# A change to a kernel

A Trainium2 kernel in Tile for eight cores. Each change is traced through the code before it is run; then its result is given, and at the end why.

## The inputs

From the reference program:

~~~python
kernel_name = 'mk_cond_seq_d2_seqx_r2_e56039'
~~~

The reference program's inputs, by name, type and shape, before any split over the cores:

~~~text
x: bfloat16 [8, 1024, 512]
cond_1024: bfloat16 [8, 512]
L0_cond_Wqkv: bfloat16 [512, 1536]
L0_cond_bqkv: bfloat16 [1536]
L0_cond_Wproj: bfloat16 [512, 512]
L0_cond_bproj: bfloat16 [512]
L0_cond_W1: bfloat16 [512, 2048]
L0_cond_b1: bfloat16 [2048]
L0_cond_W2: bfloat16 [2048, 512]
L0_cond_b2: bfloat16 [512]
L0_cond_Wt: bfloat16 [512, 3072]
L0_cond_bt: bfloat16 [3072]
L0_cond_g1: bfloat16 [512]
L0_cond_be1: bfloat16 [512]
L0_cond_g2: bfloat16 [512]
L0_cond_be2: bfloat16 [512]
L1_cond_w_proj: bfloat16 [1024, 512]
L1_cond_b_proj: bfloat16 [1024]
L1_cond_rms_weight: bfloat16 [512]
~~~

## The kernel

This version passes the check below. Parts that the changes do not touch are left out, as marked.

~~~python
from collections import deque
import concourse.bass as bass
from concourse import mybir
from concourse.masks import make_identity
BF = mybir.dt.bfloat16
F32 = mybir.dt.float32
ALU = mybir.AluOpType
ACT = mybir.ActivationFunctionType
AX = mybir.AxisListType
CHUNKS = [(0, 256), (256, 256), (512, 128), (640, 128), (768, 128), (896, 128)]
SPLIT = 33
LIGHT = 34
MAGIC = 12582912.0
EPS_Q = 1e-5
def input_shard_spec():
    return {
        "x": (("core_a", "core_b", "hbm"), None, None),
        "cond_1024": (("core_a", "core_b", "hbm"), None),
    }
def kernel(tc, ins, outs):
    nc = tc.nc
    out = outs[0]
# ... lines 23 to 26 left out
    PE, SC, DV = mybir.EngineType.PE, mybir.EngineType.Activation, mybir.EngineType.DVE
    from contextlib import ExitStack
    es = ExitStack()
    with es:
        P = es.enter_context(tc.sbuf_pool(name="const", bufs=1))
# ... lines 32 to 34 left out
        U = es.enter_context(tc.sbuf_pool(name="union", bufs=1))
        DR = es.enter_context(tc.tile_pool(name="rows_d", bufs=1, space=bass.MemoryType.DRAM))
        KB = 1024
        O_WT, O_WQKV, O_HT, O_XB, O_XN, O_WPJ, O_WL = 0, 24 * KB, 36 * KB, 44 * KB, 52 * KB, 56 * KB, 60 * KB
        O_WQ = 68 * KB
        O_PT = 70 * KB
        def pt_tile():
            return U.tile([128, 2, 512], BF, name="pt", tag="pt", bufs=10, offset=O_PT)
        ps_s = es.enter_context(tc.psum_pool(name="ps_s", bufs=3))
        ps_o = es.enter_context(tc.psum_pool(name="ps_o", bufs=1))
        ps_d = es.enter_context(tc.psum_pool(name="ps_d", bufs=1))
        def stile():
            return ps_s.tile([128, 2, 512], F32, name="s", tag="s")
        rowc = P.tile([4, 128], BF, name="rowc")
        rows = P.tile([44, 128], BF, name="rows")
        rows2 = P.tile([36, 128], BF, name="rows2")
        R = {}
        def ld_rows(eng, tile_, base, name, ap, off, n):
            eng.dma_start(
                out=tile_[off : off + n, :], in_=ap.rearrange("(a p) -> a p", p=128)
            )
            R[name] = base + off
        xb = U.tile([128, 8, 512], BF, name="xb", offset=O_XB)
        x_t = x_d.rearrange("(t p) f -> p t f", p=128)
        wt = U.tile([128, 4, 3072], BF, name="wt", offset=O_WT)
        wt_t = g("Wt").rearrange("(k p) n -> p k n", p=128)
        wqkv = U.tile([128, 4, 1536], BF, name="wqkv", offset=O_WQKV)
# ... lines 62 to 68 left out
        def ld_qk(c0):
            for o in (c0, 512 + c0):
                nc.sync.dma_start(out=wqkv[:, :, o : o + 256], in_=wqkv_t[:, :, o : o + 256])
        ld_qk(0)
        nc.sync.dma_start(out=wqkv[:, :, 1024:1536], in_=wqkv_t[:, :, 1024:1536])
        nc.sync.dma_start(out=xb[:, 4:6, :], in_=x_t[:, 4:6, :])
        nc.sync.dma_start(out=xb[:, 6:8, :], in_=x_t[:, 6:8, :])
        ld_qk(256)
        ld_rows(nc.sync, rows2, 48, "g2", g("g2"), 0, 4)
        ld_rows(nc.sync, rows2, 48, "be2", g("be2"), 4, 4)
        ld_rows(nc.sync, rows2, 48, "b1", g("b1"), 8, 16)
        ld_rows(nc.sync, rows2, 48, "bp1", l1("b_proj"), 24, 8)
        ld_rows(nc.sync, rows2, 48, "rmsw", l1("rms_weight"), 32, 4)
        nc.sync.dma_start(out=wt[:, :, 1024:2048], in_=wt_t[:, :, 1024:2048])
        nc.sync.dma_start(out=wt[:, :, 2048:3072], in_=wt_t[:, :, 2048:3072])
        wpj = U.tile([128, 4, 512], BF, name="wpj", offset=O_WPJ)
        nc.sync.dma_start(out=wpj[:], in_=g("Wproj").rearrange("(k p) n -> p k n", p=128))
        bcs = P.tile([128, 5, 512], BF, name="bcs")
        for i, ap in enumerate(
            [g("bt")[1024:1536], g("bt")[2560:3072], g("bproj"), g("b2"), c_d[0]]
        ):
            nc.sync.dma_start(out=bcs[:, i, :], in_=ap[0:512].partition_broadcast(128))
        wl = U.tile([128, 8, 512], BF, name="wl", offset=O_WL)
        nc.sync.dma_start(out=wl[:], in_=l1("w_proj").rearrange("(a p) n -> p a n", p=128))
        w1 = P.tile([128, 4, 2048], BF, name="w1")
        nc.sync.dma_start(out=w1[:], in_=g("W1").rearrange("(k p) n -> p k n", p=128))
        w2 = P.tile([128, 16, 512], BF, name="w2")
        nc.sync.dma_start(out=w2[:], in_=g("W2").rearrange("(k p) n -> p k n", p=128))
        idb = P.tile([128, 128], BF, name="idb")
        make_identity(nc, idb[:])
        ld_rows(nc.gpsimd, rows, 4, "g1", g("g1"), 24, 4)
        ld_rows(nc.gpsimd, rows, 4, "be1", g("be1"), 28, 4)
        mhalf = P.tile([128, 8], F32, name="mhalf")
        nc.vector.memset(mhalf[:], -0.5)
        onesf = P.tile([128, 128], F32, name="onesf")
        nc.vector.memset(onesf[:], 1.0)
        vaug = P.tile([128, 8, 16, 33], BF, name="vaug")
        nc.vector.memset(vaug[:, :, :, 32:33], 1.0)
        with tc.manual_schedule(engines={PE, SC, DV}):
            cols = P.tile([128, 48], F32, name="cols")
            cols2 = P.tile([128, 36], F32, name="cols2")
            warm = U.tile([128, 512], BF, name="warm", offset=O_WQ)
            nc.vector.memset(warm[:], 0.0)
            wps_ = stile()
            def warmup(n):
                for _ in range(n):
                    nc.tensor.matmul(wps_[:, 0, :], warm[:, 0:128], warm[:], start=True, stop=True)
            mv0 = sm.tile([128, 4, 2], F32, name="mv0")
            def bn0(t):
                st = sm.tile([128, 6], F32, name="st", tag="st")
                nc.vector.bn_stats(st[:], xb[:, t, :])
                nc.vector.bn_aggr(mv0[:, t, :], st[:])
            ve0 = sm.tile([128, 4], F32, name="ve0")
            rs0 = sm.tile([128, 4], F32, name="rs0")
            def pow0(o):
                nc.vector.tensor_scalar(
                    ve0[:, o : o + 2], mv0[:, o : o + 2, 1], 1e-5, None, op0=ALU.add
                )
                nc.gpsimd.tensor_tensor(
                    rs0[:, o : o + 2], ve0[:, o : o + 2], mhalf[:, 0:2], op=ALU.pow
                )
            warmup(6)
            bn0(0)
            bn0(1)
            pow0(0)
            tps = stile()
            rps = tps[:, 0, :].bitcast(BF)
            nc.tensor.transpose(rps[:, 0:4], rowc[:, :], idb[0:4, 0:4])
            bn0(2)
            nc.vector.tensor_copy(cols[:, 0:4], rps[:, 0:4])
            bn0(3)
            def col(n, i=0, m=1):
                r = R[n] + i
                return cols[:, r : r + m] if r < 48 else cols2[:, r - 48 : r - 48 + m]
            th = sm.tile([128, 4], F32, name="th")
            nc.scalar.activation(th[:], col("c", 0, 4), ACT.Tanh, scale=0.5)
            sc1 = sm.tile([128, 4], F32, name="sc1")
            nc.vector.tensor_scalar(sc1[:], th[:], 0.5, 0.5, op0=ALU.mult, op1=ALU.add)
            sc = P.tile([128, 4], BF, name="sc")
            nc.vector.tensor_tensor(sc[:], sc1[:], col("c", 0, 4), op=ALU.mult)
            scb = U.tile([128, 4, 128], BF, name="scb", offset=O_WQ + KB)
            pow0(2)
            warmup(2)
            nc.tensor.transpose(rps[:, 4:48], rows[:, :], idb[0:44, 0:44])
            warmup(6)
            def tp_cols(ps, js):
                for n, j in enumerate(js):
                    for k in range(4):
                        nc.tensor.matmul(
                            ps[:, n : n + 1],
                            wt[:, k, j * 128 : (j + 1) * 128],
                            sc[:, k : k + 1],
                            start=(k == 0),
                            stop=(k == 3),
                        )
            def mod_pre(j0, nm):
                if nm in bt1s:
                    return bt1s[nm]
                bt1 = P.tile([128, 4], F32, name="bt1" + nm)
                nc.vector.tensor_scalar(bt1[:], col("bt", j0 + 4, 4), 1.0, None, op0=ALU.add)
                bt1s[nm] = bt1
                return bt1
            bt1s = {}
            def mod_coef(ps, j0, gn, bn, nm):
                bt1 = mod_pre(j0, nm)
                s1 = sm.tile([128, 4], F32, name="s1" + nm)
                nc.vector.tensor_tensor(s1[:], ps[:, 4:8], bt1[:], op=ALU.add)
                sh = sm.tile([128, 4], F32, name="sh" + nm)
                nc.vector.tensor_tensor(sh[:], ps[:, 0:4], col("bt", j0, 4), op=ALU.add)
                a = P.tile([128, 4], F32, name="a" + nm)
                nc.vector.tensor_tensor(a[:], s1[:], col(gn, 0, 4), op=ALU.mult)
                b = P.tile([128, 4], F32, name="b" + nm)
                nc.vector.tensor_tensor(b[:], s1[:], col(bn, 0, 4), op=ALU.mult)
                nc.vector.tensor_tensor(b[:], b[:], sh[:], op=ALU.add)
                return a, b
            tp1 = stile()[:, 0, :]
            tp_cols(tp1, range(0, 8))
            tail_mode = [False]
            def ln_stats(srcs, nm):
                n = len(srcs)
                mv = sm.tile([128, 4, 2], F32, name="mv" + nm, tag="mv")
                for i, s in enumerate(srcs):
                    st = sm.tile([128, 6], F32, name="st", tag="st")
                    nc.vector.bn_stats(st[:], s)
                    nc.vector.bn_aggr(mv[:, i, :], st[:])
                ve = sm.tile([128, 4], F32, name="ve" + nm, tag="ve")
                nc.vector.tensor_scalar(ve[:, 0:n], mv[:, 0:n, 1], 1e-5, None, op0=ALU.add)
                rs = sm.tile([128, 4], F32, name="rs" + nm, tag="rs")
                nc.gpsimd.tensor_tensor(rs[:, 0:n], ve[:, 0:n], mhalf[:, 0:n], op=ALU.pow)
                return mv, rs
            hT = U.tile([128, 4, 1024], BF, name="hT", offset=O_HT)
            qT = [P.tile([128, 1024], BF, name=f"qT{j}") for j in range(4)]
            kT = [P.tile([128, 1024], BF, name=f"kT{j}") for j in range(4)]
            xns = {}
            def ln1_norm(G, pr):
                if pr == 0:
                    xns[G] = U.tile([128, 4, 512], BF, name=f"xn{G}", offset=O_XN)
                xn = xns[G]
                ts = [4 * G + 2 * pr, 4 * G + 2 * pr + 1]
                if G == 0:
                    mv, rs = mv0, rs0
                else:
                    mv, rs = ln_stats([xb[:, t, :] for t in ts], f"g{G}{pr}")
                o = 2 * pr if G == 0 else 0
                for i, t in enumerate(ts):
                    nc.vector.tensor_scalar(
                        xn[:, 2 * pr + i, :], xb[:, t, :], mv[:, o + i, 0:1], rs[:, o + i : o + i + 1],
                        op0=ALU.subtract, op1=ALU.mult,
                    )
            def ln1_tr2(G):
                xn = xns[G]
                pb = stile()[:].rearrange("p a b -> p (a b)").bitcast(BF)
                for k in range(4):
                    for i in range(4):
                        nc.tensor.transpose(
                            pb[:, k * 512 + i * 128 : k * 512 + (i + 1) * 128],
                            xn[:, i, k * 128 : (k + 1) * 128], idb[:],
                        )
                def ev():
                    for k in range(4):
                        dst = hT[:, k, G * 512 : (G + 1) * 512]
                        src = pb[:, k * 512 : (k + 1) * 512]
                        if k % 2 == 0:
                            nc.vector.tensor_scalar(
                                dst, src, a1[:, k : k + 1], b1m[:, k : k + 1],
                                op0=ALU.mult, op1=ALU.add,
                            )
                        else:
                            nc.scalar.activation(
                                dst, src, ACT.Identity,
                                bias=b1m[:, k : k + 1], scale=a1[:, k : k + 1],
                            )
                return ev
            def ln1_tr(G):
                xn = xns[G]
                for kp in range(2):
                    s = stile()
                    for kk in range(2):
                        pb = s[:, kk, :].bitcast(BF)
                        for i in range(4):
                            nc.tensor.transpose(
                                pb[:, i * 128 : (i + 1) * 128],
                                xn[:, i, (kp * 2 + kk) * 128 : (kp * 2 + kk + 1) * 128], idb[:],
                            )
                    for kk in range(2):
                        k = kp * 2 + kk
                        pb = s[:, kk, :].bitcast(BF)
                        dst = hT[:, k, G * 512 : (G + 1) * 512]
                        if kk == 0:
                            nc.vector.tensor_scalar(
                                dst, pb[:, 0:512], a1[:, k : k + 1], b1m[:, k : k + 1],
                                op0=ALU.mult, op1=ALU.add,
                            )
                        else:
                            nc.scalar.activation(
                                dst, pb[:, 0:512], ACT.Identity,
                                bias=b1m[:, k : k + 1], scale=a1[:, k : k + 1],
                            )
            def dps():
                return ps_d.tile([128, 512], F32, name="d", tag="d")
            def qk_mm(ps, ft, G):
                for k in range(4):
                    nc.tensor.matmul(
                        ps, wqkv[:, k, ft * 128 : (ft + 1) * 128],
                        hT[:, k, G * 512 : (G + 1) * 512], start=(k == 0), stop=(k == 3),
                    )
            def qk_ev(dst, ps, ft, G, act=False):
                if act:
                    nc.scalar.activation(
                        dst[:, G * 512 : (G + 1) * 512], ps, ACT.Identity, bias=col("bqkv", ft)
                    )
                else:
                    nc.vector.tensor_scalar(
                        dst[:, G * 512 : (G + 1) * 512], ps, col("bqkv", ft), None, op0=ALU.add
                    )
            def qk_proj(dst, ft, G):
                ps = dps()[:]
                qk_mm(ps, ft, G)
                qk_ev(dst, ps, ft, G)
            def qk_pair(j, G, act=False):
                s = stile()
                qk_mm(s[:, 0, :], 4 + j, G)
                qk_mm(s[:, 1, :], j, G)
                qk_ev(kT[j], s[:, 0, :], 4 + j, G)
                qk_ev(qT[j], s[:, 1, :], j, G, act)
            def qk_pair_post(j, G, qact):
                s = stile()
                qk_mm(s[:, 0, :], 4 + j, G)
                qk_mm(s[:, 1, :], j, G)
                def ev():
                    qk_ev(kT[j], s[:, 0, :], 4 + j, G, True)
                    qk_ev(qT[j], s[:, 1, :], j, G, qact)
                return ev
            def v_mm(ps, t):
                for k in range(4):
                    nc.tensor.matmul(
                        ps, hT[:, k, t * 128 : (t + 1) * 128], wqkv[:, k, 1024:1536],
                        start=(k == 0), stop=(k == 3),
                    )
            def v_ev(ps, t):
                nc.vector.tensor_copy(
                    vaug[:, t, :, 0:32], ps.rearrange("p (h d) -> p h d", d=32)
                )
            def v_proj(t):
                ps = dps()[:]
                v_mm(ps, t)
                v_ev(ps, t)
            def v_pair(t):
                s = stile()
                for i in range(2):
                    v_mm(s[:, i, :], t + i)
                for i in range(2):
                    v_ev(s[:, i, :], t + i)
            ln1_norm(0, 0)
            nc.vector.tensor_copy(cols[:, 4:48], rps[:, 4:48])
            mod_pre(0, "m1")
            ln1_norm(0, 1)
            a1, b1m = mod_coef(tp1, 0, "g1", "be1", "m1")
            ln1_tr(0)
            qk_pair(0, 0, act=True)
            nc.vector.tensor_copy(scb[:], sc[:].unsqueeze(2).to_broadcast([128, 4, 128]))
            ln1_norm(1, 0)
            ln1_norm(1, 1)
        with tc.manual_schedule(engines={PE, SC}):
            xr = P.tile([128, 8, 512], F32, name="xr")
            rw = P.tile([128, 2, 512], F32, name="rw")
            wrow, srow = (rw[:, i, :] for i in range(2))
            gb = P.tile([128, 2, 512], BF, name="gb")
            gate1, gate2 = (gb[:, i, :] for i in range(2))
            r1 = P.tile([128, 2, 512], BF, name="r1")
            wps = P.tile([128, 4, 512], BF, name="wps")
            b1c = P.tile([128, 16], F32, name="b1c")
            w2s = w2
            a2b = {}
            def f_rows2():
                ps = dps()
                pb = ps[:].bitcast(BF)
                nc.tensor.transpose(pb[:, 0:36], rows2[0:36, :], idb[0:36, 0:36])
                nc.vector.tensor_copy(cols2[:], pb[:, 0:36])
            def f_mod2():
                ps = dps()
                tp_cols(ps, range(12, 20))
                a2, b2 = mod_coef(ps, 12, "g2", "be2", "m2")
                b2b = P.tile([128, 4], BF, name="b2b")
                nc.vector.tensor_copy(b2b[:], b2[:])
                a2b["a2"], a2b["b2b"] = a2, b2b
            def f_w1bias(c, then=None):
                ps = dps()
                fs = slice(8 * c, 8 * c + 8)
                for f in range(8 * c, 8 * c + 8):
                    for k in range(4):
                        nc.tensor.matmul(
                            ps[:, f : f + 1], w1[:, k, f * 128 : (f + 1) * 128],
                            a2b["b2b"][:, k : k + 1], start=(k == 0), stop=(k == 3),
                        )
                if then is not None:
                    then(ps[:, 16:17])
                nc.vector.tensor_tensor(
                    b1c[:, fs], ps[:, fs], col("b1", 8 * c, 8), op=ALU.add
                )
                for k in range(4):
                    cs = w1[:, k, 1024 * c : 1024 * c + 1024]
                    side.appendleft((0, lambda k=k, cs=cs: nc.vector.tensor_scalar(
                        cs, cs, a2b["a2"][:, k : k + 1], None, op0=ALU.mult
                    )))
            def f_gate(dst, c0, bi):
                def f():
                    ps = dps()
                    for k in range(4):
                        nc.tensor.matmul(
                            ps[:], scb[:, k, :], wt[:, k, c0 : c0 + 512],
                            start=(k == 0), stop=(k == 3),
                        )
                    nc.vector.tensor_tensor(dst, ps[:], bcs[:, bi, :], op=ALU.add)
                return f
            bvb = P.tile([128, 4, 128], BF, name="bvb")
            def f_bv():
                nc.vector.tensor_copy(
                    bvb[:], col("bqkv", 8, 4).unsqueeze(2).to_broadcast([128, 4, 128])
                )
                ps = dps()
                for k in range(4):
                    nc.tensor.matmul(
                        ps[:], bvb[:, k, :], wpj[:, k, :], start=(k == 0), stop=(k == 3)
                    )
                rt = w2b.tile([128, 512], BF, name="rt", tag="wq2")
                nc.vector.tensor_tensor(rt[:], ps[:], bcs[:, 2, :], op=ALU.add)
                nc.vector.tensor_tensor(r1[:, 0, :], rt[:], gate1, op=ALU.mult)
                for t in range(4):
                    f_xr(t)
                for k in range(4):
                    nc.vector.tensor_tensor(wps[:, k, :], wpj[:, k, :], gate1, op=ALU.mult)
                nc.gpsimd.tensor_tensor(r1[:, 1, :], bcs[:, 3, :], gate2, op=ALU.mult)
            def f_xr(t):
                nc.gpsimd.tensor_tensor(xr[:, t, :], xb[:, t, :], r1[:, 0, :], op=ALU.add)
            def f_w2s(k0):
                nc.vector.tensor_tensor(
                    w2s[:, k0 : k0 + 2, :], w2[:, k0 : k0 + 2, :],
                    gate2.unsqueeze(1).to_broadcast([128, 2, 512]), op=ALU.mult,
                )
            def f_w2p(k):
                nc.gpsimd.tensor_tensor(w2s[:, k, :], w2[:, k, :], gate2, op=ALU.mult)
            def f_l1_a():
                cb = bcs[:, 4, :]
                am = sm.tile([128, 1], F32, name="am")
                nc.vector.tensor_reduce(
                    am[:], cb, axis=AX.X, op=ALU.max, apply_absolute_value=True
                )
                nc.vector.tensor_scalar(am[:], am[:], EPS_Q, None, op0=ALU.max)
                ivs = P.tile([128, 1], F32, name="ivs")
                nc.vector.tensor_scalar(ivs[:], am[:], 1.0 / 127.0, None, op0=ALU.mult)
                scl = P.tile([128, 1], F32, name="scl")
                nc.vector.reciprocal(scl[:], am[:])
                nc.vector.tensor_scalar(scl[:], scl[:], 127.0, None, op0=ALU.mult)
                cf = w1b.tile([128, 512], F32, name="cf", tag="cbt")
                nc.vector.tensor_scalar(cf[:], cb, scl[:], MAGIC, op0=ALU.mult, op1=ALU.add)
                nc.vector.tensor_scalar(
                    cf[:], cf[:], MAGIC + 127.0, MAGIC - 128.0, op0=ALU.min, op1=ALU.max
                )
                cq = U.tile([128, 512], BF, name="cq", offset=O_WQ)
                nc.vector.tensor_scalar(cq[:], cf[:], -MAGIC, None, op0=ALU.add)
                rsum = P.tile([128, 8], F32, name="rsum")
                a2b["cq"], a2b["rsum"], a2b["ivs"] = cq, rsum, ivs
            def f_l1_s(a):
                jk = w2b.tile([128, 512], BF, name="jk", tag="jk")
                nc.scalar.activation(
                    jk[:], wl[:, a, :], ACT.Abs, accum_out=a2b["rsum"][:, a : a + 1]
                )
            def f_l1_b(ps):
                rs1 = sm.tile([128, 1], F32, name="rs1")
                nc.vector.tensor_reduce(rs1[:], a2b["rsum"][:], axis=AX.X, op=ALU.add)
                nc.tensor.matmul(ps, onesf[:], rs1[:], start=True, stop=True)
                mean = P.tile([128, 1], F32, name="mean")
                nc.vector.tensor_scalar(
                    mean[:], ps, 1.0 / (1024 * 512), EPS_Q, op0=ALU.mult, op1=ALU.max
                )
                hi = P.tile([128, 2], F32, name="hi")
                nc.vector.tensor_scalar(hi[:, 0:1], mean[:], 0.5, None, op0=ALU.mult)
                nc.vector.tensor_scalar(hi[:, 1:2], mean[:], -0.5, None, op0=ALU.mult)
                emb = P.tile([128, 2, 8], F32, name="emb2")
                a2b["emb2"], a2b["mean"], a2b["hi"] = emb, mean, hi
            def f_l1_q(a, i):
                t3 = w2b.tile([128, 512], BF, name="wq3", tag="wq3")
                nc.vector.scalar_tensor_tensor(
                    t3[:], wl[:, a, :], a2b["hi"][:, i : i + 1], a2b["cq"][:],
                    op0=ALU.is_lt if i else ALU.is_gt, op1=ALU.mult,
                    accum_out=a2b["emb2"][:, i, a : a + 1],
                )
            def f_l1_c():
                emb = P.tile([128, 8], F32, name="emb")
                a2b["emb"] = emb
                e2 = a2b["emb2"]
                nc.vector.tensor_tensor(emb[:], e2[:, 0, :], e2[:, 1, :], op=ALU.subtract)
                nc.vector.tensor_scalar(
                    emb[:], emb[:], a2b["mean"][:], a2b["ivs"][:], op0=ALU.mult, op1=ALU.mult
                )
                nc.vector.tensor_tensor(emb[:], emb[:], col("bp1", 0, 8), op=ALU.add)
                nc.vector.scalar_tensor_tensor(
                    emb[:, 0:4], emb[:, 0:4], 1.0, col("rmsw", 0, 4), op0=ALU.add, op1=ALU.mult
                )
            def f_l1_bc():
                rows_d = DR.tile([1024], F32, name="l1_rows")
                nc.sync.dma_start(
                    out=rows_d[:].rearrange("(a p) -> p a", p=128), in_=a2b["emb"][:]
                )
                for i, dst in enumerate((wrow, srow)):
                    nc.sync.dma_start(
                        out=dst, in_=rows_d[512 * i : 512 * i + 512].partition_broadcast(128)
                    )
            chains = []
            def qt_pair(j):
                s = stile()
                for i in range(2):
                    qk_mm(s[:, i, :], j + i, 1)
                for i in range(2):
                    qk_ev(qT[j + i], s[:, i, :], j + i, 1)
            pre = {
                0: lambda: qk_pair_post(1, 0, True),
                1: lambda: v_pair(0),
                2: lambda: ln1_tr2(1),
                3: lambda: v_pair(4),
                4: lambda: v_pair(6),
                5: lambda: qk_pair_post(2, 0, False),
                6: lambda: qk_pair_post(3, 0, False),
            }
            def l1_fin():
                f_l1_c()
                f_l1_d(0)
            at = {
                0: lambda: v_proj(2),
                1: lambda: v_proj(3),
                2: lambda: qk_proj(kT[0], 4, 1),
                3: lambda: qk_proj(kT[1], 5, 1),
                4: f_rows2,
                5: lambda: qk_proj(kT[2], 6, 1),
                6: lambda: qk_proj(kT[3], 7, 1),
                7: f_mod2,
                8: f_gate(gate1, 1024, 0),
                9: f_gate(gate2, 2560, 1),
                10: f_bv,
                11: lambda: f_w1bias(0),
                12: lambda: qk_proj(qT[0], 0, 1),
                13: lambda: f_w1bias(1, f_l1_b),
                14: lambda: qk_proj(qT[1], 1, 1),
                15: lambda: qk_proj(qT[2], 2, 1),
                16: lambda: qk_proj(qT[3], 3, 1),
            }
            side = deque()
            actq = deque()
            side.append((4, f_l1_a))
            for a in range(8):
                actq.append((5, lambda a=a: f_l1_s(a)))
            for k0 in range(0, 8, 2):
                side.append((12, lambda k0=k0: f_w2s(k0)))
            for a in range(8):
                for i in range(2):
                    side.append((15, lambda a=a, i=i: f_l1_q(a, i)))
            side.append((15, f_l1_c))
            poolq = deque((11, lambda k=k: f_w2p(k)) for k in range(8, 16))
            poolq.extend((24, lambda t=t: f_xr(t)) for t in range(4, 8))
            cond2 = deque([f_l1_bc])
            def run_need(p):
                if p in pre:
                    return pre.pop(p)()
            def take_side(p):
                if side and p >= side[0][0]:
                    side.popleft()[1]()
            def slot(p):
                if poolq and p >= poolq[0][0]:
                    poolq.popleft()[1]()
                hold = [c for c in chains if c["st"].get("held")]
                if hold:
                    hold[0]["q"].popleft()[2]()
                    hold[0]["p"] = p
                    take_side(p)
                    return
                if p in at:
                    at.pop(p)()
                    take_side(p)
                    return
                if p > 15 and not side and cond2:
                    cond2.popleft()()
                for ch in sorted(eligible(), key=lambda c: c["q"][0][0] not in ("ot", "proj", "h2")):
                    q = ch["q"]
                    if p >= mlp_from and q[0][0] != "burst" and p >= q[0][1] + ch["p"]:
                        q.popleft()[2]()
                        ch["p"] = p
                        take_side(p)
                        return
                for _ in range(3):
                    take_side(p)
            def light(p):
                if p < LIGHT or p in at or any(c["st"].get("held") for c in chains):
                    return
                for ch in eligible():
                    q = ch["q"]
                    if q[0][0] in ("ot", "h2") and p >= q[0][1] + ch["p"]:
                        q.popleft()[2]()
                        ch["p"] = p
                        return
            def eligible():
                r = []
                for i, ch in enumerate(chains):
                    if ch["q"] and not any(
                        c["q"] for c in chains[: i - 1 if ch["small"] else i]
                        if c["small"] == ch["small"]
                    ):
                        r.append(ch)
                return r
            def burst_chain(p):
                if any(c["st"].get("held") for c in chains):
                    return None
                for ch in eligible():
                    if ch["q"][0][0] == "burst" and p >= ch["p"] + ch["q"][0][1] and p > w2_ready:
                        return ch
                return None
            finq = deque()
            def step_fin():
                if finq and not side and not cond2:
                    finq.popleft()[1]()
            def drain_fin(tk):
                while finq and finq[0][0] <= tk:
                    l1_done()
                    finq.popleft()[1]()
            def l1_done():
                while side:
                    side.popleft()[1]()
                while cond2:
                    cond2.popleft()()
            mlp_from, w2_ready = 18, 19
            deferred = []
            def flush():
                d = list(deferred)
                deferred.clear()
                for f in d:
                    f()
            ev_tiles = {}
            tail_cc = []
            def ev_tile(tk):
                return U.tile(
                    [128, 8, 512], BF, name=f"every_{tk}",
                    offset=O_PT + (tk - 6) * 8 * KB if tk >= 6 else O_WT + (tk % 2) * 8 * KB,
                )
            def send(cc, recv, dst, src):
                inc = cc.remote_dma_broadcast_einops(
                    dst[:], src[:], remote_sem=recv, repeat="R p f -> S p R f"
                )
                cc.wait_inc(recv, inc, acquire=[dst[:]])
            def bcast(dst, src):
                if tail_cc:
                    send(tail_cc[0], tail_cc.pop(1), dst, src)
                    return
                with tc.collective(
                    replica_groups=[list(range(8))], shared_outs=[dst[:]], sems=1
                ) as cc:
                    send(cc, cc.sems[0], dst, src)
            def mlp_chunk(ci, p0, last):
                q0, Q = CHUNKS[ci]
                nq = Q // 128
                on = on_tiles[ci]
                t0 = q0 // 128
                st = {"u": 0}
                small = Q == 128
                nsm = ci % 2
                x1 = U.tile(
                    [128, nq, 512], F32, name=f"x1_{ci}",
                    offset=O_HT + ((4 + 2 * nsm) * KB if small else 0),
                )
                o_x1b = (4, 10)[nsm] if small else (ci % 2) * 6
                x1b = U.tile([128, nq, 512], F32, name=f"x1b_{ci}", offset=O_XB + o_x1b * KB)
                onT = U.tile(
                    [128, 4, Q], BF, name=f"onT_{ci}", offset=O_WPJ + ((2 + nsm) * KB if small else 0)
                )
                if small:
                    o_s = (O_WT + 22 * KB, O_WT + 20 * KB)[nsm]
                    xn2 = U.tile([128, nq, 512], BF, name=f"xn2_{ci}", offset=o_s)
                    h2T = U.tile([128, 4, Q], BF, name=f"h2T_{ci}", offset=o_s + KB)
                    o_h = (O_WQKV + 8 * KB, O_WT + 16 * KB)[nsm]
                else:
                    xn2 = w1b.tile([128, 2, 512], BF, name="xn2", tag="xn2")
                    h2T = w1b.tile([128, 4, 256], BF, name="h2T", tag="h2T")
                    o_h = O_WQKV
                h1 = U.tile([128, 16, Q], BF, name=f"h1_{ci}", offset=o_h)
                gT = h1
                def f_ot():
                    ps = dps()
                    pb = ps[:].bitcast(BF)
                    for k in range(4):
                        for qs in range(nq):
                            nc.tensor.transpose(
                                pb[:, k * Q + qs * 128 : k * Q + (qs + 1) * 128],
                                on[:, qs, k * 128 : (k + 1) * 128], idb[:],
                            )
                    nc.vector.tensor_copy(
                        onT[:, :, 0:Q], pb[:, 0 : 4 * Q].rearrange("p (k q) -> p k q", k=4)
                    )
                def f_proj(qs):
                    ps = dps()
# ... lines 667 to 671 left out
                    nc.vector.tensor_tensor(x1[:, qs, :], ps[:], xr[:, t0 + qs, :], op=ALU.add)
                    mv, rs = ln_stats([x1[:, qs, :]], f"c{ci}{qs}")
                    deferred.append(
                        lambda: nc.vector.tensor_scalar(
                            xn2[:, qs, :], x1[:, qs, :], mv[:, 0, 0:1], rs[:, 0:1],
                            op0=ALU.subtract, op1=ALU.mult,
                        )
                    )
                def f_h2():
                    for i in range(nq):
                        (nc.vector if tail_mode[0] else nc.gpsimd).tensor_tensor(x1b[:, i, :], x1[:, i, :], r1[:, 1, :], op=ALU.add)
                    ps = dps()
                    pb = ps[:].bitcast(BF)
# ... lines 685 to 694 left out
                def w1_mm(ps, u):
                    for i in range(fpu):
                        f = u * fpu + i
                        for k in range(4):
                            nc.tensor.matmul(
                                ps[:, i * Q : (i + 1) * Q], w1[:, k, f * 128 : (f + 1) * 128],
                                h2T[:, k, 0:Q], start=(k == 0), stop=(k == 3),
                            )
                def w1_ev(ps, u):
                    nc.vector.tensor_tensor(
                        h1[:, u * fpu : (u + 1) * fpu, 0:Q],
                        ps.rearrange("p (f q) -> p f q", q=Q),
                        b1c[:, u * fpu : (u + 1) * fpu].unsqueeze(2).to_broadcast([128, fpu, Q]),
                        op=ALU.add,
                    )
                def f_w1(u):
                    st["u"] = u + 1
                    ps = dps()[:]
                    w1_mm(ps, u)
                    w1_ev(ps, u)
                def w1_pair(u):
                    s = stile()
                    for i in range(2):
                        w1_mm(s[:, i, :], u + i)
                    for i in range(2):
                        w1_ev(s[:, i, :], u + i)
# ... lines 721 to 723 left out
                def f_gelu(hh):
                    fs = slice(hf, 16) if hh else slice(0, hf)
                    nc.scalar.activation(gT[:, fs, 0:Q], h1[:, fs, 0:Q], ACT.Gelu)
# ... lines 727 to 741 left out
                def f_w2h(qs, part):
                    st["held"] = part == 0
                    if part == 0:
                        st["d"] = dps()[:]
                    for k in range(part * 8, part * 8 + 8):
                        nc.tensor.matmul(
                            st["d"], gT[:, k, qs * 128 : (qs + 1) * 128], w2s[:, k, :],
                            start=(k == 0), stop=(k == 15),
                        )
                    if part == 1:
                        st["n"] = qs + 1
                        f_fin([qs], st["d"])
                def t_gelu(u, n):
                    nc.scalar.activation(
                        gT[:, u * fpu : (u + n) * fpu, 0:Q], h1[:, u * fpu : (u + n) * fpu, 0:Q], ACT.Gelu
                    )
                def t_w1(u):
                    w1_pair(u)
                    t_gelu(u, 1)
                    t_gelu(u + 1, 1)
                def t_w1s(u):
                    ps = stile()[:, 0, :]
                    w1_mm(ps, u)
                    w1_ev(ps, u)
                    t_gelu(u, 1)
                def t_w2(part):
                    if part == 0:
                        st["s"] = stile()
                    f_w2(part)
                def w2_half(k0, h):
                    for k in range(k0, k0 + 8):
                        nc.tensor.matmul(
                            st["s2"][h][:, 0, 0:256], gT[:, k, 0:128],
                            w2s[:, k, 256 * h : 256 * h + 256], start=(k == 0), stop=(k == 15),
                        )
                def t_w2cols(h):
                    if h == 0:
# ... lines 779 to 781 left out
                        st["x2"] = U.tile([128, 512], F32, name="x2_7", offset=O_WL + 2 * KB)
                        st["xw"] = U.tile([128, 512], F32, name="xw_7", offset=O_WL + 6 * KB)
                        st["ms"] = sm.tile([128, 2], F32, name="ms", tag="ms")
# ... lines 785 to 790 left out
                    jk = w2b.tile([128, 512], BF, name="jk", tag="jk")
# ... lines 792 to 798 left out
                    me = sm.tile([128, 1], F32, name="me")
                    nc.vector.tensor_scalar(me[:], ms[:, 0:1], ms[:, 1:2], 1e-6, op0=ALU.add, op1=ALU.add)
                    inv = sm.tile([128, 2], F32, name="inv", tag="inv")
                    nc.gpsimd.tensor_tensor(inv[:, 0:1], me[:], mhalf[:, 0:1], op=ALU.pow)
                    nc.vector.tensor_tensor(xw[:, hs], x2[:, hs], wrow[:, hs], op=ALU.mult)
                    for i in range(2):
                        cs = slice(256 * i, 256 * i + 256)
                        yo = U.tile([128, 256], BF, name=f"yo_7_{i}", offset=O_WQ + KB + i * 512)
# ... lines 807 to 842 left out
                def f_w2(part):
                    for qs in range(nq):
                        f_w2q(qs, part)
                    if part == 3:
                        f_fin(range(nq))
                def f_w2q(qs, part):
                    ps = st["s"][:, qs, :]
                    for k in range(part * 4, part * 4 + 4):
                        nc.tensor.matmul(
                            ps, gT[:, k, qs * 128 : (qs + 1) * 128], w2s[:, k, :],
                            start=(k == 0), stop=(k == 15),
                        )
                def f_fin(qr, dsrc=None):
                    if t0 + qr[0] > 1 and not last:
                        l1_done()
                    drain_fin(t0 + qr[0] - 2)
                    ms = sm.tile([128, 2], F32, name="ms", tag="ms")
                    x2s = []
                    for n, qs in enumerate(qr):
                        tk = t0 + qs
                        x2 = U.tile([128, 512], F32, name=f"x2_{tk}", offset=O_WL + (tk % 2) * 2 * KB)
                        x2s.append(x2)
                        nc.vector.tensor_tensor(x2[:], st["s"][:, qs, :] if dsrc is None else dsrc, x1b[:, qs, :], op=ALU.add)
                    for n, qs in enumerate(qr):
                        jk = w2b.tile([128, 512], BF, name="jk", tag="jk")
# ... lines 868 to 872 left out
                    inv = sm.tile([128, 2], F32, name="inv", tag="inv")
                    nc.gpsimd.tensor_tensor(inv[:, 0:len(qr)], ms[:, 0:len(qr)], mhalf[:, 0:len(qr)], op=ALU.pow)
                    if tail_mode[0]:
                        for n, qs in enumerate(qr):
                            tk = t0 + qs
                            xw = U.tile([128, 512], F32, name=f"xw_{tk}", offset=O_WL + 4 * KB + (tk % 2) * 2 * KB)
# ... lines 879 to 883 left out
                def t_yo(tk, xw, inv):
                    yo = U.tile([128, 512], BF, name=f"yo_{tk}", offset=O_WQ + (tk % 2) * KB)
                    nc.vector.scalar_tensor_tensor(
                        yo[:], xw[:], inv, srow, op0=ALU.mult, op1=ALU.add
                    )
                    every = ev_tiles.pop(tk)
                    bcast(every, yo)
                    nc.sync.dma_start(
                        out=out[:, tk * 128 : tk * 128 + 128, :].rearrange("r p f -> p r f"), in_=every[:]
                    )
                def f_fin2(qr, x2s, inv):
                    ys = []
                    for n, qs in enumerate(qr):
                        tk = t0 + qs
                        y = U.tile([128, 512], F32, name=f"y_{tk}", offset=O_WL + 4 * KB + (tk % 2) * 2 * KB)
# ... lines 899 to 902 left out
                    for n, qs in enumerate(qr):
                        tk = t0 + qs
                        yo = U.tile([128, 512], BF, name=f"yo_{tk}", offset=O_WQ + (tk % 2) * KB)
                        nc.gpsimd.tensor_tensor(
                            yo[:], ys[n][:], srow, op=ALU.add
                        )
# ... lines 909 to 912 left out
                        )
                q = deque()
                q.append(("ot", p0 + 1, f_ot))
                for qs in range(nq):
# ... lines 917 to 935 left out
            SCALE = 32.0**-0.5
# ... lines 937 to 950 left out
            def emit_exp(p, ss):
                ci, j, kb, kpb = periods[p]
                q0, Q = CHUNKS[ci]
                W = Q * kpb
                res = []
                for s in ss:
                    pt = pt_tile()
                    nc.scalar.activation(pt[:, :, 0:W], s[:, :, 0:W], ACT.Exp, scale=SCALE)
                    res.append(pt)
                return res
            def emit_av(p, key, pts):
# ... lines 962 to 964 left out
                if kb == 0:
                    o_ps["t"] = ps_o.tile([128, 2, 4, 33], F32, name="o", tag="o")
                o = o_ps["t"]
                for i in range(kpb):
                    kt = kb * kpb + i
                    for qs in range(nq):
                        for h in range(4):
                            nc.tensor.matmul(
                                o[:, qs, h, :],
                                pts[h // 2][:, h % 2, i * Q + qs * 128 : i * Q + (qs + 1) * 128],
                                vaug[:, kt, 4 * j + h, :],
                                start=(kt == 0 and qs == 0 and h == 0), stop=(kt == 7),
                                skip_group_check=True,
                            )
                if kb == 8 // kpb - 1:
                    if j == 0:
                        on_tiles[ci] = P.tile([128, CHUNKS[ci][1] // 128, 512], BF, name=f"on_{ci}")
                    on = on_tiles[ci]
                    rec = sm.tile([128, 2, 4], F32, name="rec", tag="rec")
# ... lines 984 to 992 left out
            NP = len(periods)
# ... lines 994 to 996 left out
            def avs(p, upto, limit):
                nonlocal nav
                n = 0
                while nav < NP and n < limit and av_order[nav] in done and done[av_order[nav]][0] <= upto:
                    emit_av(p, av_order[nav], done.pop(av_order[nav])[1])
                    nav += 1
                    n += 1
            def run_periods(lo, hi):
                nonlocal ss
                for p in range(lo, hi):
                    bc = burst_chain(p)
                    if bc is not None:
# ... lines 1009 to 1012 left out
                        bc["p"] = p
                        ss = bc["q"].popleft()[2](lambda: emit_qk(p + 1) if p + 1 < NP else None)
                        continue
                    post = run_need(p)
# ... lines 1017 to 1019 left out
                    if post is not None:
                        post()
                    if actq and p >= actq[0][0]:
                        actq.popleft()[1]()
                    old = list(deferred)
                    deferred.clear()
# ... lines 1026 to 1034 left out
        with tc.manual_schedule(engines={PE, SC, DV}):
# ... lines 1036 to 1042 left out
            tails = [
                [0.5 if ch["q"][0][0] == "ot" else 0.0, deque(ch["tail"](ch["q"]))]
                for ch in chains if ch["q"]
            ]
# ... lines 1047 to 1050 left out
            for h in range(2):
                ev_tiles[(7, h)] = U.tile(
                    [128, 8, 256], BF, name=f"every_7_{h}", offset=O_PT + (8 + 4 * h) * KB
                )
            outs_t = [ev_tiles[tk] for tk in tks[:-1]] + [ev_tiles[(7, h)] for h in range(2)]
        with (
            tc.manual_schedule(engines={PE, SC, DV, mybir.EngineType.Pool}),
            tc.collective(
                replica_groups=[list(range(8))], shared_outs=[e[:] for e in outs_t], sems=len(outs_t)
            ) as cc,
        ):
            if True:
                tail_cc.append(cc)
                tail_cc.extend(cc.sems)
                prev_t = None
                while any(t[1] for t in tails):
# ... lines 1067 to 1070 left out
                    now = max(now, t[0])
                    fn, cost, lat = t[1].popleft()
                    if t is prev_t:
                        flush()
# ... lines 1075 to 1084 left out
~~~

## The check

Each version is built for the chip and then run in the instruction-level simulator with its race detector on. The run must end, and the outputs must be finite and agree with the reference within bounds. A version can fail by a data race, a semaphore race, a deadlock, NaN or inf, wrong values, a read of memory that it has not written, or a refusal by the build. The simulator fills memory that was never written with NaN and refuses most reads of bytes that still belong to an earlier tile. Tile gives a tile its slot at its first write; tiles of one tag take their slots in the order in which the code first writes them, while other ready work may be reordered; a deadlock over slots is found when the kernel is built.

## Change 1, to the kernel above

~~~diff
--- before.py
+++ after.py
@@ -329,7 +329,7 @@
             nc.vector.tensor_copy(scb[:], sc[:].unsqueeze(2).to_broadcast([128, 4, 128]))
             ln1_norm(1, 0)
             ln1_norm(1, 1)
-        with tc.manual_schedule(engines={PE, SC}):
+        with tc.manual_schedule(engines={PE, SC, mybir.EngineType.Pool}):
             xr = P.tile([128, 8, 512], F32, name="xr")
             rw = P.tile([128, 2, 512], F32, name="rw")
             wrow, srow = (rw[:, i, :] for i in range(2))
~~~

### Trace

1. The diff has one hunk. It adds `mybir.EngineType.Pool` to the engine set of the middle `tc.manual_schedule`, which spans the attention periods below `SPLIT` and the MLP work written in them. No buffer, bank, semaphore, tag, shape or index is edited. Only the order of GpSimd work in that block is touched: `f_xr`, `f_w2p`, the `r1[:, 1, :]` product in `f_bv`, the `pow` in `ln_stats` and `f_fin`, and the `x1b` sums in `f_h2`.

2. Meaning of the set. PE and SC were already issued as written; Pool could be reordered by readiness. After the hunk Pool is taken to follow the written order. VectorE stays free. The last block already uses a set with Pool and opens `tc.collective` inside it, so the combination is accepted by the builder.

3. Does written order break plain data dependencies? Each producer of a Pool operand is written before its consumer: `gate2` (at 9) before `f_bv` (at 10) and before `f_w2p` (from 11); `r1[:, 0, :]` before `f_xr`; `ve` before the `pow`. A free VectorE can run those without Pool passing anything. This closes: true dependencies point backwards in the text.

4. Operand legality and memory sizes are unaltered, and the Pool operands printed here are SBUF tiles, as the Trainium skill's PSUM page demands of GpSimd.

5. Slots are another matter, because a release may depend on an access written later. Which Pool writes are the first write of a tile laid over an older one? `x1b = U.tile([128, nq, 512], F32, ..., offset=O_XB + o_x1b * KB)` is such a tile. For chunk 0, `o_x1b` is 0 and `nq` is 2, so it covers 4 KiB per partition from 44 KiB to 48 KiB. `xb` is `[128, 8, 512]` BF at `O_XB`, 8 KiB from 44 to 52 KiB. The two overlap on `xb[:, 0:4, :]`.

6. Who still reads `xb`? `f_xr(t)` reads `xb[:, t, :]` on GpSimd. `f_bv` runs t = 0..3 at period 10. The other four come from `poolq.extend((24, lambda t=t: f_xr(t)) for t in range(4, 8))`. `slot` pops at most one entry a call: `f_w2p` for k = 8..15 go out at about 11 to 18, then nothing until 24, then t = 4, 5, 6, 7 at 24, 25, 26, 27 at the earliest. A burst period executes `continue` and can push them later. `xb` is one tile, so its slot is freed after all accessors, including t = 7, though chunk 0 overlays only t 0..3.

7. When is the first write of `x1b_0` written? It is in `f_h2`: `(nc.vector if tail_mode[0] else nc.gpsimd).tensor_tensor(x1b[:, i, :], ...)`, on GpSimd since `tail_mode` starts False. Chunk 0 has W at most 512, so two key tiles per period are consistent with Q = 256, giving 4 periods per j and 16 in all. With `mlp_from` 18 and `at` occupying 0..16, the chain can do `f_ot` near 18, then `f_proj(0)`, `f_proj(1)`, then `f_h2`, at one step per slot: about 21 with unit delays. The delays after "ot", and the period order, are left out, so the exact period is not established; any value below 27 precedes `f_xr(7)`.

8. Follow that order. Pool reaches the `x1b_0` sum and needs the bytes of `xb`. `xb` is released only after `f_xr(4..7)`, which are later on the same Pool order. Before the change the scheduler could take those ready `f_xr` first, since `xr` and `r1` wait for nothing in `f_h2`. With written order on Pool nothing can pass: the sum waits for the release, and the release waits for instructions behind the sum. VectorE freedom does not help.

9. Other overlays, briefly. `x1` at `O_HT` is first written by VectorE, after the `hT` readers at period 16 at the latest. `x2` at `O_WL` is preceded by `l1_done()` for later tiles and is a VectorE write. `yo` over `cq` at `O_WQ` comes after the `f_l1_q` readers, since `step_fin` needs `side` empty and `drain_fin` calls `l1_done` first. These show no Pool cycle. Collective internals and parts of `f_fin2` are left out.

10. Weighing: no race is created by tighter ordering, and no value changes. The riskiest access is the first `x1b_0` write ahead of the last `xb` reads. It most likely forms a slot cycle found when the kernel is built; the reservation is the unprinted chain delays, which could place `f_h2` after period 27. The forecast is deadlock.

Verdict before the run: it deadlocks (chance of passing: 32 in 100).

### Result

The version deadlocked.

~~~text
concourse.bass_interp.DeadlockException: Deadlock detected!
Tile x1b_0_1213 (needed by I-1502, InstTensorTensor from kernel.py::682) is waiting for a slot of tag 'offset=45056 bytes=4096 bufs=1 align_bytes=32' of pool 'union' (bufs=1); live tiles on the bytes of that tag's free slots: xb_123.
Tile d_1895 (needed by I-1896, InstMatmult from kernel.py::747) is waiting for a slot of tag 'd' (without tag= or offset=, a tile's tag is its name) of pool 'ps_d' (bufs=1); all of that tag's slots are held by d_1832.
If the tiles on a line above must be live at the same time, raise bufs= for their tag or give some of them another tag.
If tiles on the same bytes must be live at the same time, give one of them other bytes, for example with offset= or a larger ring window.
Core 0, ins I-1503, InstTensorTensor from kernel.py::682 deadlocked waiting for instruction I-1502, InstTensorTensor from kernel.py::682 to start in instruction I-1503
Core 0, ins I-1549, InstTensorTensor from kernel.py::403 deadlocked waiting for instruction I-1503, InstTensorTensor from kernel.py::682 to start in instruction I-1549
Core 0, ins I-1593, InstTensorTensor from kernel.py::403 deadlocked waiting for instruction I-1549, InstTensorTensor from kernel.py::403 to start in instruction I-1593
Core 0, ins I-1636, InstTensorTensor from kernel.py::403 deadlocked waiting for instruction I-1593, InstTensorTensor from kernel.py::403 to start in instruction I-1636
Core 0, ins I-1851, InstTensorTensor from kernel.py::865 deadlocked waiting for instruction I-1502, InstTensorTensor from kernel.py::682 to complete in instruction I-1851
Core 0, ins I-1853, InstTensorScalarPtr from kernel.py::868 deadlocked waiting for instruction I-1851, InstTensorTensor from kernel.py::865 to complete in instruction I-1853
Core 0, ins I-1854, InstTensorScalarPtr from kernel.py::872 deadlocked waiting for instruction I-1853, InstTensorScalarPtr from kernel.py::868 to complete in instruction I-1854
[cut]
~~~

## Trying a fix

Step 8 already has this cycle. I-1502 (line 682), the first write of `x1b_0` at 45056, waits for `xb_123`. Line 403 is `f_xr`: I-1549, I-1593 and I-1636 stand behind it on Pool. `d_1832` and line 865 only follow. All `xb` sums must precede `f_h2`; `f_bv` already has `r1[:, 0, :]`.

~~~diff
--- before.py
+++ after.py
@@ -395,5 +395,5 @@
                 nc.vector.tensor_tensor(rt[:], ps[:], bcs[:, 2, :], op=ALU.add)
                 nc.vector.tensor_tensor(r1[:, 0, :], rt[:], gate1, op=ALU.mult)
-                for t in range(4):
+                for t in range(8):
                     f_xr(t)
                 for k in range(4):
@@ -526,5 +526,4 @@
             side.append((15, f_l1_c))
             poolq = deque((11, lambda k=k: f_w2p(k)) for k in range(8, 16))
-            poolq.extend((24, lambda t=t: f_xr(t)) for t in range(4, 8))
             cond2 = deque([f_l1_bc])
             def run_need(p):
~~~

All eight `f_xr` are now written at period 10, before any chain can start at 18, so no reader of `xb` stands behind `x1b_0` or `x1b_1` on Pool. Values and bytes stay the same: `xr` is one persistent tile. The new order only lets `f_w2p` wait behind four more sums. A second Pool cycle in the left-out parts of `f_fin2` or the collectives remains possible, but the printed overlays of `yo` and `x1b` release backwards in the text. A pass is likely. Chance of passing: 87 in 100.

The patched version passed the check.

The run confirms that writing the last four `f_xr` calls in `f_bv` clears the build; the patched version was not run on a chip. It cures the fault with Pool still in the set, and gives up the late, spread placement of those sums. `x1b_1`, also laid over `xb`, is covered. "The new order only lets `f_w2p` wait" is too narrow: the `r1[:, 1, :]` product is written behind the four sums too.

## Why change 1 failed

The deciding rule is that a tile laid over an older one cannot take its slot until every use of the older tile, read or write, has run, while an engine in the set issues in written order. The message shows both halves: a live tile on the wanted bytes, and a chain of waits. Before the change the late `f_xr` entries were harmless because Pool was outside the set, so ready ones could pass the stalled sum.

On a chip. The build stops while the instructions are being ordered, so no program exists and nothing reaches a chip.

The trace in hindsight. The forecast was right. Steps 5, 6 and 8 decided it and hold: the overlay, the late `f_xr` calls, and Pool held to written order. Step 7 rested on left-out chain delays, a guess it admitted, and step 2's written order was taken, not shown. The message settles both as far as the cycle needs: three `f_xr` instructions stand behind the `f_h2` sums. Step 8 names `f_xr(4..7)` behind the sum; the message prints three such calls, and the cycle is the same. The trace did not foresee the `d` line, a likely consequence. It named no second fault, and the pass of the patched version, with Pool kept in the set, shows none that the check finds.

To carry over. When an engine is added to a `manual_schedule` set, check each first write on that engine of a tile laid over an older one, and see whether any use of the older tile is written later on the same engine, or depends on an instruction that is.
